# A change to a kernel

A Trainium2 kernel in raw Bass. Each change is traced through the code before it is run; then its result is given, and at the end why.

## The inputs

From the reference program:

~~~python
kernel_name = 'mk_gnn_preln_d1_gnn_r8_fca230'
_drawn_inputs = setup_inputs
def setup_inputs(seed: int=0):
    np.random.seed(seed)
    _w = jnp.asarray
    def _rec_inputs():
        import jax
        import jax.numpy as jnp
        _gk = jax.random.key(seed)
        x = -0.000202 + 1 * jax.random.normal(jax.random.fold_in(_gk, 1), (6250, 64), jnp.float32)
        _s = jax.random.randint(jax.random.fold_in(_gk, 2), (100000,), 0, 6250, jnp.int32)
        _d = jax.random.randint(jax.random.fold_in(_gk, 3), (100000,), 0, 6250, jnp.int32)
        _loop = jnp.arange(6250, dtype=jnp.int32)
        src = jnp.concatenate([_s, _d, _loop])
        dst = jnp.concatenate([_d, _s, _loop])
        _o = jnp.argsort(dst, stable=True)
        src = src[_o]
        dst = dst[_o]
        edge_attr_64 = -5.16925e-05 + 1.00005 * jax.random.normal(jax.random.fold_in(_gk, 11), (206250, 64), jnp.float32)
        return (x, src, dst, edge_attr_64)
    x, src, dst, edge_attr_64 = _rec_inputs()
    def _L0_gnn_setup():
        import jax, jax.numpy as jnp
        import numpy as np
        N_NODES = 12500
        N_EDGES = 200000
        D = 64
        key = jax.random.key(seed)
        ks = jax.random.split(key, 7)
        x = jax.random.normal(ks[0], (N_NODES, D), dtype=jnp.float32)
        edge_index = jax.random.randint(ks[1], (2, N_EDGES), 0, N_NODES, dtype=jnp.int64)
        edge_attr = jax.random.normal(ks[2], (N_EDGES, D), dtype=jnp.float32)
        s = 1.0 / np.sqrt(D)
        W1 = jax.random.normal(ks[3], (D, D), dtype=jnp.float32) * s
        b1 = jnp.zeros((D,), dtype=jnp.float32)
        W2 = jax.random.normal(ks[4], (D, D), dtype=jnp.float32) * s
        b2 = jnp.zeros((D,), dtype=jnp.float32)
        return {'x': x, 'edge_index': edge_index, 'edge_attr': edge_attr, 'W1': W1, 'b1': b1, 'W2': W2, 'b2': b2}
    _L0_gnn_all = _L0_gnn_setup()
    _L0_gnn_in = {k: v for k, v in _L0_gnn_all.items() if k in ('W1', 'b1', 'W2', 'b2')}
    del _L0_gnn_all
    return {'x': x, 'src': src, 'dst': dst, 'edge_attr_64': edge_attr_64, 'L0_gnn_W1': _L0_gnn_in['W1'], 'L0_gnn_b1': _L0_gnn_in['b1'], 'L0_gnn_W2': _L0_gnn_in['W2'], 'L0_gnn_b2': _L0_gnn_in['b2']}
def setup_inputs(seed=0):
    import zlib
    import numpy as np
    out = dict(_drawn_inputs(seed))
    spreads = {'L0_gnn_b1': (0.0, 0.8), 'L0_gnn_b2': (0.0, 0.8)}
    factors = {}
    for name, (base, spread) in spreads.items():
        noise = np.random.default_rng([zlib.crc32(name.encode()), seed]).standard_normal(out[name].shape)
        drawn = base * np.exp(spread * noise) if base else spread * noise
        out[name] = jnp.asarray(drawn.astype(out[name].dtype))
    for name, factor in factors.items():
        out[name] = (out[name] * factor).astype(out[name].dtype)
    return out
~~~

## The kernel

This version passes the check below. Parts that the changes do not touch are left out, as marked.

~~~python
from contextlib import ExitStack
import numpy as np
import concourse.bass as bass
from concourse import mybir
from concourse.alu_op_type import AluOpType as ALU
ACT = mybir.ActivationFunctionType
F32 = mybir.dt.float32
I32 = mybir.dt.int32
AX_X = mybir.AxisListType.X
P = 128
D = 64
EPS = 1e-5
N_NODES = 6250
N_EDGES = 206250
NODES_PER_PART = -(-N_NODES // P)
NODES_PAD = NODES_PER_PART * P
GROUP = 7
N_GROUPS = NODES_PER_PART // GROUP
assert N_GROUPS * GROUP == NODES_PER_PART
TILES_PER_CHUNK = 13
CHUNK = TILES_PER_CHUNK * P
N_CHUNKS = -(-N_EDGES // CHUNK)
EDGES_PAD = N_CHUNKS * CHUNK
SLOTS = 4
PAIR = 2
PAIRS = SLOTS // PAIR
TURNS = N_CHUNKS // SLOTS
assert TURNS * SLOTS == N_CHUNKS
STEP = round(P * N_NODES / N_EDGES)
MARGIN = 2 * STEP
SPAN = 5 * STEP
WIN = (TILES_PER_CHUNK - 1) * STEP + SPAN
AGG_COLS = MARGIN + NODES_PAD + WIN
BLOCK = 64
N_BLOCKS = NODES_PAD // BLOCK
BANK = 512
TURN_ROWS = (4, GROUP - 4)
FIRST_HALF = 4
POOL_CENTRES = (1, 3, 5)
STEP_COLS = GROUP * P // 2
EARLY_GROUPS = N_GROUPS - 1
EARLY_NODES = EARLY_GROUPS * GROUP * P
LAST_ROWS = 3
PARTS = [range(g * GROUP, (g + 1) * GROUP) for g in range(EARLY_GROUPS)] + \
    [range(EARLY_GROUPS * GROUP, NODES_PER_PART - LAST_ROWS), range(NODES_PER_PART - LAST_ROWS, NODES_PER_PART)]
PENULT = EARLY_GROUPS
LAST = PENULT + 1
LAST_NODES = PARTS[LAST][0] * P
LAST_CHUNK = -(-LAST_NODES * N_EDGES // (N_NODES * CHUNK)) + 4
STEPS = [(part, start, start + STEP_COLS) for part in range(EARLY_GROUPS) for start in (0, STEP_COLS)] + \
    [(part, 0, len(PARTS[part]) * P) for part in (PENULT, LAST)]
EARLY_CHUNK = -(-EARLY_NODES * N_EDGES // (N_NODES * CHUNK)) + 4
EARLY_TURNS = range(28, TURNS)
assert SLOTS * EARLY_TURNS[0] <= EARLY_CHUNK + 2
PE_TILES = (4, 4, 4, 4)
PE_FIRST = (3, 4, 4, 4)
PE_LAST = ((4, 4, 4, 4), (3, 4, 3, 4), (3, 3, 2, 2))
PE_MAX = max(PE_TILES)
PE_TURN = sum(PE_TILES)
assert PE_FIRST[-1] == PE_TILES[-1] and PE_MAX == max(*PE_FIRST, *PE_LAST[0], *PE_LAST[1], *PE_LAST[2])
CAND = GROUP
KEY_BLOCKS = N_GROUPS
CAND_BANKS = 4
F16 = mybir.dt.float16
BF16 = mybir.dt.bfloat16
SCALE = 2048.0
assert D ** 0.5 * SCALE < 65504
ROUND = 1.5 * 2.0 ** 23
def pe_tiles(t, u):
    if isinstance(t, int):
        return PE_FIRST[u] if t == 0 else PE_LAST[t - EARLY_TURNS[0]][u] if t in EARLY_TURNS else PE_TILES[u]
    return PE_TILES[u]
def pool_tiles(t, u):
    return TILES_PER_CHUNK - pe_tiles(t, u)
def pe_before(t, u, i=0):
    if isinstance(t, int):
        return sum(pe_tiles(c // SLOTS, c % SLOTS) for c in range(t * SLOTS + u)) + i
    return t * PE_TURN + (sum(PE_FIRST) - PE_TURN + sum(PE_TILES[:u]) + i)
def pool_through(t, u):
    if isinstance(t, int):
        return sum(pool_tiles(k, u) for k in range(t + 1))
    return t * pool_tiles(1, u) + pool_tiles(0, u)
def cand_bank(t, u, i):
    if isinstance(t, int) and t == 0:
        return (sum(PE_FIRST[:u]) + i + PE_TURN - sum(PE_FIRST)) % CAND_BANKS
    if isinstance(t, int) and t in EARLY_TURNS:
        return (pe_before(t, u, i) - pe_before(EARLY_TURNS[0], 0)) % CAND_BANKS
    return (sum(PE_TILES[:u]) + i) % CAND_BANKS
def bank_uses_before(t, u, i):
    if isinstance(t, int):
        used = [pe_before(k // SLOTS, k % SLOTS, j) + 1 for k in range(t * SLOTS + u + 1)
                for j in range(pe_tiles(k // SLOTS, k % SLOTS))
                if (k < t * SLOTS + u or j < i) and cand_bank(k // SLOTS, k % SLOTS, j) == cand_bank(t, u, i)]
        return used[-1] if used else None
    place = sum(PE_TILES[:u]) + i
    same = [q for q in range(place) if q % CAND_BANKS == place % CAND_BANKS]
    if same:
        return pe_before(t, 0, same[-1] + 1)
    return pe_before(t, 0, [q for q in range(PE_TURN) if q % CAND_BANKS == place % CAND_BANKS][-1] + 1 - PE_TURN)
EARLY_AT = EARLY_CHUNK + 5
assert EARLY_AT + EARLY_GROUPS < N_CHUNKS and N_CHUNKS - SLOTS < LAST_CHUNK < N_CHUNKS
def early_first(c):
    return c - EARLY_AT if 0 <= c - EARLY_AT < EARLY_GROUPS else None
PENULT_STEP, LAST_STEP = len(STEPS) - 2, len(STEPS) - 1
def steps_through(part):
    return sum(p <= part for p, _, _ in STEPS)
def early_second(c):
    return early_first(c - 1)
def build(nc, x_rows, x_cols, src_t, src_keys, src_cands, dst_t, base_t, edges_t, w1, b1, w2, b2, out):
    h_table = nc.dram_tensor("h_table", [NODES_PAD, D], F32, kind="Internal").ap()
    h_store = h_table.rearrange("(a p b) d -> p a (b d)", a=N_GROUPS, p=P)
    key_table = nc.dram_tensor("key_table", [P, P * PE_MAX], F16, kind="Internal").ap()
    with ExitStack() as ctx:
        def sb(name, shape, dt=F32):
            return ctx.enter_context(nc.sbuf_tensor(name, shape, dt))
        def sem(name):
            return ctx.enter_context(nc.semaphore(name))
# ... lines 118 to 157 left out
        gath = [sb(f"gath{u}", [P, TILES_PER_CHUNK, D]) for u in range(SLOTS)]
        msg = [sb(f"msg{u}", [P, TILES_PER_CHUNK, D]) for u in range(SLOTS)]
        onehot = [sb(f"onehot{u}", [P, TILES_PER_CHUNK, WIN]) for u in range(SLOTS)]
        src_k = sb("src_k", [P, P * PE_MAX], I32)
        key_h = sb("key_h", [P, P * PE_MAX], F16)
# ... lines 163 to 165 left out
        key_iota = sb("key_iota", [P, KEY_BLOCKS])
        table_hi = sb("table_hi", [P, KEY_BLOCKS, D, CAND], F16)
        table_lo = sb("table_lo", [P, KEY_BLOCKS, D, CAND], F16)
        key_pair = [sb(f"key_pair{h}", [P, PAIR, P * PE_MAX], F16) for h in range(PAIRS)]
        key = [key_pair[u // PAIR][:, u % PAIR, :] for u in range(SLOTS)]
        keyhot = [sb(f"keyhot{i}", [P, KEY_BLOCKS, P * PE_MAX], F16) for i in range(2)]
        quot_k = [keyhot[0][:, 2 * i:2 * i + 2, :].rearrange("p a e -> p (a e)").bitcast(F32) for i in range(2)]
        scratch = x_sq[:, :, :].rearrange("p j d -> p (j d)")[:, 0:4 * N_CHUNKS * PE_MAX]
        src_cf, quot_c0, quot_c1, cand = [
            scratch[:, i * N_CHUNKS * PE_MAX:(i + 1) * N_CHUNKS * PE_MAX].rearrange("p (c r) -> p c r", r=PE_MAX)
            for i in range(4)]
        picked = [sb(f"picked{i}", [P, D, CAND]) for i in range(PE_MAX)]
        agg = sb("agg", [D, AGG_COLS])
        w1_sb = sb("w1_sb", [D, D])
        w2_sb = sb("w2_sb", [D + 1, D])
        b1_sb = sb("b1_sb", [D, 1])
        stray, stray_lo = [
            done.rearrange("p a b -> p (a b)")[:, 0:N_CHUNKS * TILES_PER_CHUNK]
            .rearrange("p (c r) -> p c r", r=TILES_PER_CHUNK) for done in (out_sb[:, :, :], cand_mask[:, :, :])]
        stray_rel = sb("stray_rel", [P, TILES_PER_CHUNK])
        stray_hot = keyhot[0][:, 0:4, :].rearrange("p a e -> p (a e)")[:, 0:2 * TILES_PER_CHUNK * BLOCK].bitcast(F32) \
            .rearrange("p (r w) -> p r w", w=BLOCK)
        ps = [ctx.enter_context(nc.psum_tensor(f"ps{i}", [P, BANK], F32)) for i in range(4)]
        ps_cand = [ctx.enter_context(nc.psum_tensor(f"ps_cand{i}", [P, BANK], F32)) for i in range(CAND_BANKS)]
        x_loaded = [sem(f"x_loaded{g}") for g in range(N_GROUPS)]
        meta_loaded = sem("meta_loaded")
        keys_loaded = sem("keys_loaded")
        dve_sums = sem("dve_sums")
        places_made = sem("places_made")
        masks_made = sem("masks_made")
        ones_made = sem("ones_made")
        weights_loaded = sem("weights_loaded")
        consts_made = sem("consts_made")
        iota_made = sem("iota_made")
        zeros_made = sem("zeros_made")
        place_step = sem("place_step")
        ident_made = sem("ident_made")
        mean_ready = sem("mean_ready")
        centred_by_pool = sem("centred_by_pool")
        dve_step = sem("dve_step")
        centred = sem("centred")
        squared = sem("squared")
        summed_sq = sem("summed_sq")
        std_ready = sem("std_ready")
        h_ready = sem("h_ready")
        h_stored = sem("h_stored")
        turned = sem("turned")
        turned_copied = sem("turned_copied")
# ... lines 214 to 232 left out
        scattered = sem("scattered")
        accumulated = sem("accumulated")
        g_free = sem("g_free")
        g_idx_loaded = sem("g_idx_loaded")
# ... lines 237 to 243 left out
        g_step = sem("g_step")
        g_accumulated = sem("g_accumulated")
        layer1_done = sem("layer1_done")
        z1_ready = sem("z1_ready")
# ... lines 248 to 255 left out
        def gather_rows(u, tiles, signal, released=None):
            for r in range(tiles):
                if released is not None and r in released:
                    nc.gpsimd.wait_ge(cands_ready, released[r])
                    nc.gpsimd.sem_inc(slot_taken, 1)
                nc.gpsimd.indirect_dma_start(
                    out=gath[u][:, r, :], out_offset=None, in_=h_table,
                    in_offset=bass.IndirectOffsetOnAxis(ap=idx[u][:, r:r + 1], axis=0),
                ).then_inc(signal, 16)
        def window_hots(u):
            flat = onehot[u][:, :, :].rearrange("p r w -> p (r w)")
            def hots(r, whole):
                if whole:
                    return flat[:, r * (WIN - STEP):r * (WIN - STEP) + WIN], slice(0, WIN)
                return onehot[u][:, r, 0:SPAN], slice(r * STEP, r * STEP + SPAN)
            return hots
        def stray_hots(r, whole):
            return stray_hot[:, r, :], slice(0, BLOCK)
        def first(t):
            return isinstance(t, int) and t == 0
        def back(t, u, n):
            return (t, u - n) if u >= n else (t - 1, u - n + SLOTS)
        def iota_grid(n):
            return iota_f[:, 0:n].unsqueeze(1).to_broadcast([P, TILES_PER_CHUNK, n])
        def scatter(u, hots, bank, signal):
            for r in range(TILES_PER_CHUNK):
                hot, cols = hots(r, r in (0, TILES_PER_CHUNK - 1))
                last = nc.tensor.matmul(bank[0:D, cols], msg[u][:, r, :], hot, start=(r == 0),
                                        stop=(r == TILES_PER_CHUNK - 1))
            last.then_inc(signal, 1)
        def message(u):
            return nc.scalar.activation(msg[u][:, :, :], edge_sum, ACT.Relu)
        def centre(engine, g):
            return engine.tensor_tensor(x_a[:, group_rows(g), :], x_a[:, group_rows(g), :],
                                        row_mean[:, group_rows(g)].unsqueeze(2).to_broadcast([P, GROUP, D]),
                                        ALU.subtract)
        def group_rows(g):
            return slice(g * GROUP, (g + 1) * GROUP)
        def first_layer(k, bank, done, last_read):
            part, start, stop = STEPS[k]
            node = MARGIN + PARTS[part][0] * P
            if last_read is not None:
                nc.tensor.wait_ge(*last_read)
            nc.tensor.matmul(bank[0:D, 0:stop - start], w1_sb[:, :], agg[:, node + start:node + stop],
                             start=True, stop=True).then_inc(done, 1)
        def first_relu(k, bank, done, ready):
            part, start, stop = STEPS[k]
            nc.scalar.wait_ge(done, k + 1)
            nc.scalar.activation(z1[0:D, part % 2, start:stop], bank[0:D, 0:stop - start], ACT.Relu,
                                 bias=b1_sb[:, 0:1]).then_inc(ready, 1)
        def second_layer(part, bank, ready, done, last_read):
            nc.tensor.wait_ge(ready, steps_through(part))
            if last_read is not None:
                nc.tensor.wait_ge(*last_read)
            for i in range(len(PARTS[part])):
                last = nc.tensor.matmul(bank[:, i * D:(i + 1) * D], z1[:, part % 2, i * P:(i + 1) * P],
                                        w2_sb[:, :], start=True, stop=True)
            last.then_inc(done, 1)
        def part_rows(part):
            return slice(PARTS[part][0], PARTS[part][-1] + 1)
        def add_residual(part, bank, done, ready):
            nc.vector.wait_ge(done, part + 1)
            nc.vector.tensor_tensor(out_sb[:, part_rows(part), :], x_b[:, part_rows(part), :],
                                    bank[:, 0:len(PARTS[part]) * D].rearrange("p (j d) -> p j d", d=D),
                                    ALU.add).then_inc(ready, 1)
        def store_out(part, ready, stored):
            nc.sync.wait_ge(ready, part + 1)
            nc.sync.dma_start(out[:, part_rows(part), :], out_sb[:, part_rows(part), :]).then_inc(stored, 16)
        block = ctx.enter_context(nc.Block())
        @block.sync
        def _(sp):
            sp.dma_start(src_k[:, :], src_keys).then_inc(keys_loaded, 16)
# ... lines 328 to 334 left out
            for h in range(PAIRS):
                sp.dma_start(key_pair[h][:, :, :].rearrange("p c e -> p (c e)"),
                             key_table[h * PAIR:(h + 1) * PAIR].rearrange("c e -> (c e)").partition_broadcast(P)
                             ).then_inc(key_loaded[h], 16)
            for g in range(N_GROUPS):
                sp.wait_ge(h_ready, g + 1)
                sp.dma_start(h_store[:, g, :], h_a[:, group_rows(g), :].rearrange("p b d -> p (b d)")
                             ).then_inc(h_stored, 16)
            for h in range(PAIRS):
                sp.dma_start(edge_pair[h][:, :, :, :], edges_t[:, h * PAIR:(h + 1) * PAIR, :, :]
                             ).then_inc(edge_loaded[h], 16)
            sp.dma_start(b1_sb[:, :], b1).then_inc(weights_loaded, 16)
            sp.dma_start(w1_sb[:, :], w1).then_inc(weights_loaded, 16)
            sp.dma_start(w2_sb[0:D, :], w2).then_inc(weights_loaded, 16)
            sp.dma_start(w2_sb[D:D + 1, :], b2).then_inc(weights_loaded, 16)
            sp.dma_start(x_b[:, :, :], x_cols).then_inc(weights_loaded, 16)
            def load_pair(t, h):
                rows = bass.ds(t * SLOTS + h * PAIR, PAIR)
                end = (h + 1) * PAIR
                sp.wait_ge(keyhot_ready, t * SLOTS + (end - SLOTS))
                sp.dma_start(key_pair[h][:, :, :].rearrange("p c e -> p (c e)"),
                             key_table[rows].rearrange("c e -> (c e)").partition_broadcast(P)
                             ).then_inc(key_loaded[h], 16)
                for u in range(h * PAIR, end):
                    sp.wait_ge(gathered[u], 16 * pool_through(t - 1, u) if isinstance(t, int) else
# ... lines 360 to 378 left out
                for part in range(LAST):
                    store_out(part, again_out, again_stored)
                sp.wait_ge(again_stored, 16 * LAST)
            store_out(LAST, out_ready, out_stored)
            sp.wait_ge(out_stored, 16 * len(PARTS))
        @block.gpsimd
        def _(pool):
            nc.gpsimd.iota(iota_i[:, :], [[1, P]], base=0, channel_multiplier=0).then_inc(iota_made, 1)
            nc.gpsimd.iota(iota_p[:, :], [[0, 1]], base=0, channel_multiplier=1).then_inc(iota_made, 1)
            nc.gpsimd.iota(key_iota_i[:, :], [[P, KEY_BLOCKS]], base=0, channel_multiplier=1).then_inc(iota_made, 1)
            nc.gpsimd.iota(tile_start[:, :], [[STEP, TILES_PER_CHUNK]], base=-MARGIN,
                           channel_multiplier=0).then_inc(iota_made, 1)
            pool.wait_ge(iota_made, 4)
            for g in POOL_CENTRES:
                pool.wait_ge(mean_ready, g + 1)
                centre(nc.gpsimd, g).then_inc(centred_by_pool, 1)
            pool.wait_ge(meta_loaded, 16 * 3)
            nc.gpsimd.tensor_tensor(rel_0[:, :, :], dst_i[:, :, :],
                                    base_i[:, :].unsqueeze(2).to_broadcast([P, N_CHUNKS, TILES_PER_CHUNK]),
                                    ALU.subtract).then_inc(place_step, 1)
            pool.wait_ge(place_step, 1)
            nc.gpsimd.tensor_tensor(rel[:, :, :], rel_0[:, :, :],
                                    tile_start[:, :].unsqueeze(1).to_broadcast([P, N_CHUNKS, TILES_PER_CHUNK]),
                                    ALU.subtract).then_inc(places_made, 1)
            pool.wait_ge(h_stored, 16 * N_GROUPS)
            for u in range(SLOTS):
                pool.wait_ge(idx_loaded[u // PAIR], 16)
                gather_rows(u, pool_tiles(0, u), gathered[u])
            def gather_chunk(t, u):
                pool.wait_ge(idx_loaded[u // PAIR], t * 16 + 16)
                pool.wait_ge(summed, t * SLOTS + (u + 1 - SLOTS))
                old_t, old_u = back(t, u, 2)
                n, m = pool_tiles(t, u), pe_tiles(old_t, old_u)
                gather_rows(u, n, gathered[u], {i * n // m: pe_before(old_t, old_u, i) + 1 for i in range(m)})
            with pool.Fori(1, EARLY_TURNS[0]) as t:
                for u in range(SLOTS):
                    gather_chunk(t, u)
            for t in EARLY_TURNS:
                for u in range(SLOTS):
                    gather_chunk(t, u)
            pool.wait_ge(flag_ready, 1)
            flag = pool.value_load(outside_i[0:1, 0:1], min_val=0, max_val=P)
            with pool.If(flag > 0):
                with pool.Fori(0, N_CHUNKS) as c:
                    pool.wait_ge(g_free, c + 1)
                    pool.wait_ge(g_idx_loaded, c * 16 + 16)
                    pool.sem_inc(slot_taken, 1)
                    gather_rows(0, TILES_PER_CHUNK, g_gathered)
        @block.scalar
        def _(act):
            for g in range(0, N_GROUPS, 2):
                act.dma_start(x_a[:, group_rows(g), :], x_rows[:, g, :, :]).then_inc(x_loaded[g], 16)
            act.dma_start(src_c[:, :, :], src_cands).then_inc(meta_loaded, 16)
            act.dma_start(dst_i[:, :, :], dst_t).then_inc(meta_loaded, 16)
            act.dma_start(base_i[:, :], base_t.partition_broadcast(P)).then_inc(meta_loaded, 16)
            act.wait_ge(consts_made, 1)
            nc.scalar.activation(root_seen[:, :], eps_col[:, :], ACT.Sqrt)
            for g in range(N_GROUPS):
                if g in POOL_CENTRES:
                    act.wait_ge(centred_by_pool, POOL_CENTRES.index(g) + 1)
                else:
                    act.wait_ge(centred, g + 1 - sum(k < g for k in POOL_CENTRES))
                nc.scalar.activation(x_sq[:, group_rows(g), :], x_a[:, group_rows(g), :], ACT.Square
                                     ).then_inc(squared, 1)
            for groups in (range(FIRST_HALF), range(FIRST_HALF, N_GROUPS)):
                j = slice(groups[0] * GROUP, (groups[-1] + 1) * GROUP)
                act.wait_ge(summed_sq, groups[-1] + 1)
                nc.scalar.activation(row_std[:, j], row_ssq[:, j], ACT.Sqrt, bias=eps_col[:, 0:1],
                                     scale=1.0 / D).then_inc(std_ready, 1)
            agg_rows = agg[0:D, MARGIN:MARGIN + NODES_PAD].rearrange("d (a p b) -> d a b p", a=N_GROUPS, b=GROUP)
            for g in range(N_GROUPS):
                act.wait_ge(h_ready, g + 1)
                nc.scalar.activation(table_hi[:, g, :, :], h_a[:, group_rows(g), :].rearrange("p b d -> p d b"),
                                     ACT.Copy, scale=SCALE).then_inc(table_hi_made, 1)
                for bank, n in enumerate(TURN_ROWS):
                    b = sum(TURN_ROWS[:bank])
                    act.wait_ge(turned, g * len(TURN_ROWS) + bank + 1)
                    nc.scalar.activation(agg_rows[:, g, b:b + n, :],
                                         ps[bank][0:D, 0:n * P].rearrange("d (b p) -> d b p", p=P),
                                         ACT.Copy).then_inc(turned_copied, 1)
            def round_chunk(t, u, between=None):
                act.wait_ge(summed, t * SLOTS + (u + 1))
                message(u).then_inc(msg_ready, 1)
                if between is not None:
                    for k in (2 * between, 2 * between + 1):
                        first_relu(k, ps[2 + k % 2], layer1_done, z1_ready)
            with act.Fori(0, EARLY_TURNS[0]) as t:
                for u in range(SLOTS):
                    round_chunk(t, u)
            act.wait_ge(table_made, N_GROUPS)
            act.wait_ge(masks_made, 1)
            nc.scalar.activation(z1[D:D + 1, :, :].rearrange("p k n -> p (k n)"),
                                 cand_mask[D:D + 1, :, :].rearrange("p t b -> p (t b)")[:, 0:4 * STEP_COLS],
                                 ACT.Copy, scale=0.0, bias=1.0).then_inc(ones_made, 1)
            act.wait_ge(weights_loaded, 16 * 5)
            for t in EARLY_TURNS:
                for u in range(SLOTS):
                    round_chunk(t, u, early_first(t * SLOTS + u + 1))
            first_relu(PENULT_STEP, ps[2], layer1_done, z1_ready)
            act.wait_ge(flag_ready, 1)
            flag = act.value_load(outside_i[0:1, 0:1], min_val=0, max_val=P)
            with act.If(flag > 0):
                with act.Fori(0, N_CHUNKS) as c:
                    act.wait_ge(g_summed, c + 1)
                    message(0).then_inc(g_msg, 1)
                for k in range(LAST_STEP):
                    first_relu(k, ps[k % 2], again_layer1, again_z1)
            first_relu(LAST_STEP, ps[2], layer1_done, z1_ready)
        @block.vector
        def _(dve):
            steps = [0]
            def then(ins):
                steps[0] += 1
                ins.then_inc(dve_step, 1)
                dve.wait_ge(dve_step, steps[0])
# ... lines 494 to 503 left out
            def quotient(out, steps_of, n):
                then(nc.vector.tensor_scalar(steps_of[0], n, 1.0 / CAND, -(CAND // 2) / CAND, ALU.mult, ALU.add))
                then(nc.vector.tensor_scalar(steps_of[1], steps_of[0], ROUND, None, ALU.add))
                return nc.vector.tensor_scalar(out, steps_of[1], -ROUND, None, ALU.add)
            dve.wait_ge(keys_loaded, 16)
            quotient(key_h[:, :], quot_k, src_k[:, :]).then_inc(keys_made, 1)
            def compare_keys(t, u):
                n = pe_tiles(t, u) * P
                dve.wait_ge(key_loaded[u // PAIR], t * 16 + 16)
                if u >= 2 or not first(t):
                    dve.wait_ge(cands_ready, pe_before(*back(t, u, 1)))
                for a in range(KEY_BLOCKS):
                    last = nc.vector.tensor_scalar(keyhot[u % 2][:, a, 0:n], key[u][:, P * PE_MAX - n:],
                                                   key_iota[:, a:a + 1], 1.0 / SCALE, ALU.is_equal, ALU.mult)
                last.then_inc(keyhot_ready, 1)
            def means(g):
                dve.wait_ge(dve_sums, g + 1)
                nc.vector.tensor_scalar(row_mean[:, group_rows(g)], row_sum[:, group_rows(g)], 1.0 / D, None,
                                        ALU.mult).then_inc(mean_ready, 1)
                if g not in POOL_CENTRES:
                    dve.wait_ge(mean_ready, g + 1)
                    centre(nc.vector, g).then_inc(centred, 1)
            for g in range(N_GROUPS):
                dve.wait_ge(x_loaded[g], 16)
                nc.vector.tensor_reduce(row_sum[:, group_rows(g)], x_a[:, group_rows(g), :], AX_X,
                                        ALU.add).then_inc(dve_sums, 1)
                if g >= 1:
                    means(g - 1)
            means(N_GROUPS - 1)
            for g in range(N_GROUPS):
                dve.wait_ge(squared, g + 1)
                nc.vector.tensor_reduce(row_ssq[:, group_rows(g)], x_sq[:, group_rows(g), :], AX_X,
                                        ALU.add).then_inc(summed_sq, 1)
            for half, groups in enumerate((range(FIRST_HALF), range(FIRST_HALF, N_GROUPS))):
                j = slice(groups[0] * GROUP, (groups[-1] + 1) * GROUP)
                dve.wait_ge(std_ready, half + 1)
                then(nc.vector.reciprocal(row_rstd[:, j], row_std[:, j]))
                for g in groups:
# ... lines 542 to 553 left out
            def candidate_masks(chunks):
                tiles = slice(chunks.start * PE_MAX, chunks.stop * PE_MAX)
                n = tiles.stop - tiles.start
                return nc.vector.tensor_tensor(cand_mask[:, tiles, :],
                                               cand[:, chunks, :].rearrange("p c r -> p (c r)").unsqueeze(2)
                                               .to_broadcast([P, n, CAND]),
                                               iota_f[:, 0:CAND].unsqueeze(1).to_broadcast([P, n, CAND]),
                                               ALU.is_equal)
            def candidate_numbers():
                then(nc.vector.tensor_copy(src_cf[:, :, :], src_c[:, :, :]))
                then(quotient(quot_c0[:, :, :], (quot_c0[:, :, :], quot_c1[:, :, :]), src_cf[:, :, :]))
                then(nc.vector.scalar_tensor_tensor(out=cand[:, :, :], in0=quot_c0[:, :, :], scalar=-float(CAND),
                                                    in1=src_cf[:, :, :], op0=ALU.mult, op1=ALU.add))
            def largest_place():
                then(nc.vector.tensor_reduce(rel_max[:, :], rel[:, :, :], mybir.AxisListType.XY, ALU.max))
            def smallest_place():
                then(nc.vector.tensor_reduce(rel_min[:, :], rel[:, :, :], mybir.AxisListType.XY, ALU.min))
# ... lines 571 to 583 left out
            def combine(t, u, between=None):
                c = t * SLOTS + u
                if u > 0 or not first(t):
                    dve.wait_ge(selected, pe_before(t, u))
                for i in range(pe_tiles(t, u)):
# ... lines 589 to 594 left out
                if between is not None:
                    add_residual(between, ps[3], layer2_done, out_ready)
                for i in range(pe_tiles(t, u)):
                    dve.wait_ge(masked, pe_before(t, u, i) + 1)
                    nc.vector.tensor_reduce(gath[u][:, pool_tiles(t, u) + i, :], picked[i][:, :, :], AX_X,
                                            ALU.add).then_inc(selected, 1)
                nc.vector.tensor_tensor(onehot[u][:, :, 0:SPAN], iota_grid(SPAN),
                                        rel[:, bass.ds(c, 1), :].rearrange("p c r -> p (c r)").unsqueeze(2)
                                        .to_broadcast([P, TILES_PER_CHUNK, SPAN]),
                                        ALU.is_equal).then_inc(onehot_ready, 1)
            def sum_edges(t, u):
                dve.wait_ge(edge_loaded[u // PAIR], t * 16 + 16)
                dve.wait_ge(gathered[u], 16 * pool_through(t, u) if isinstance(t, int) else
                            t * (16 * pool_tiles(1, u)) + 16 * pool_tiles(0, u))
                dve.wait_ge(selected, pe_before(t, u, pe_tiles(t, u)))
                if u > 0 or not first(t):
                    dve.wait_ge(msg_ready, t * SLOTS + u)
                nc.vector.tensor_tensor(edge_sum, gath[u][:, :, :], edge[u],
                                        ALU.add).then_inc(summed, 1)
            def window_base(t, u):
                return dve.value_load(base_i[0:1, bass.ds(t * SLOTS + u, 1)], min_val=0, max_val=N_NODES - 1)
            def accumulate(t, u, base=None):
                if base is None:
                    base = window_base(t, u)
                dve.wait_ge(scattered, t * SLOTS + u + 1)
                dve.wait_ge(accumulated, t * SLOTS + u + 1)
                nc.vector.tensor_tensor(agg[:, bass.ds(base, WIN)], agg[:, bass.ds(base, WIN)],
                                        ps[u % 2][0:D, 0:WIN], ALU.add).then_inc(accumulated, 1)
            def chunk(t, u, since=4, between=None):
                if since > 0:
                    compare_keys(t, u)
                if since >= 1:
                    combine(*back(t, u, 1), between)
                if since >= 2:
                    sum_edges(*back(t, u, 2))
                if since >= 4:
                    accumulate(*back(t, u, 4))
            dve.wait_ge(meta_loaded, 16 * 3)
            candidate_numbers()
            then(candidate_masks(slice(0, SLOTS)))
            dve.wait_ge(places_made, 1)
            compare_keys(0, 1)
            combine(0, 0)
            candidate_masks(slice(SLOTS, N_CHUNKS)).then_inc(masks_made, 1)
            chunk(0, 2, since=2)
            chunk(0, 3, since=3)
            nc.vector.memset(agg[0:D, 0:MARGIN], 0.0)
            dve.wait_ge(turned_copied, N_GROUPS * len(TURN_ROWS))
            nc.vector.memset(agg[0:D, MARGIN + NODES_PAD:], 0.0).then_inc(accumulated, 1)
            with dve.Fori(1, EARLY_TURNS[0]) as t:
                for u in range(SLOTS):
                    chunk(t, u)
            dve.wait_ge(weights_loaded, 16 * 5)
            for t in EARLY_TURNS:
                for u in range(SLOTS):
                    chunk(t, u, between=early_second(t * SLOTS + u - 1))
                    if t == EARLY_TURNS[0] and u < 3:
                        (largest_place, smallest_place, outside_edges)[u]()
                    if (t, u) == (EARLY_TURNS[0], 3):
                        dve.wait_ge(outside_counted, 1)
                        nc.vector.tensor_copy(outside_i[0:1, 0:1], ps[2][0:1, 0:1]).then_inc(flag_ready, 1)
            combine(TURNS - 1, SLOTS - 1)
            bases = [window_base(TURNS - 1, u) for u in range(SLOTS)]
            sum_edges(TURNS - 1, SLOTS - 2)
            sum_edges(TURNS - 1, SLOTS - 1)
            accumulate(TURNS - 1, 0, bases[0])
            accumulate(TURNS - 1, 1, bases[1])
            for u in range(2, SLOTS):
                accumulate(TURNS - 1, u, bases[u])
            dve.wait_ge(accumulated, 1 + N_CHUNKS)
            add_residual(PENULT, ps[3], layer2_done, out_ready)
            dve.wait_ge(flag_ready, 1)
            flag = dve.value_load(outside_i[0:1, 0:1], min_val=0, max_val=P)
            with dve.If(flag > 0):
# ... lines 669 to 674 left out
                nc.vector.scalar_tensor_tensor(out=stray_lo[:, :, :], in0=dst_i[:, :, :], scalar=1.0,
                                               in1=stray[:, :, :], op0=ALU.add, op1=ALU.mult).then_inc(g_step, 1)
                dve.wait_ge(g_step, 3)
                nc.vector.tensor_scalar(stray[:, :, :], stray_lo[:, :, :], -1.0, None, ALU.add).then_inc(g_step, 1)
                dve.wait_ge(g_step, 4)
                nc.vector.memset(stray_lo[:, 0, 0:1], 0.0).then_inc(g_free, 1)
                with dve.Fori(0, N_CHUNKS) as c:
# ... lines 682 to 685 left out
                    nc.vector.tensor_tensor(edge_sum, gath[0][:, :, :], edge[0],
                                            ALU.add).then_inc(g_summed, 1)
                    dve.wait_ge(g_msg, c + 1)
                    nc.vector.memset(stray_lo[:, 0, 0:1], 0.0).then_inc(g_free, 1)
                    with dve.Fori(0, N_BLOCKS) as b:
                        done = c * N_BLOCKS + b
                        dve.wait_ge(g_step, done + c + 5)
                        nc.vector.tensor_tensor(stray_hot, iota_grid(BLOCK),
                                                stray_rel[:, :].unsqueeze(2).to_broadcast([P, TILES_PER_CHUNK, BLOCK]),
                                                ALU.is_equal).then_inc(g_onehot, 1)
                        dve.wait_ge(g_onehot, done + 1)
                        nc.vector.tensor_scalar(stray_rel[:, :], stray_rel[:, :], -float(BLOCK), None,
                                                ALU.add).then_inc(g_step, 1)
                        dve.wait_ge(g_scattered, done + 1)
                        block = bass.ds(b * BLOCK + MARGIN, BLOCK)
                        nc.vector.tensor_tensor(agg[:, block], agg[:, block], ps[0][0:D, 0:BLOCK], ALU.add).then_inc(g_accumulated, 1)
                        dve.wait_ge(g_accumulated, done + 1)
                for part in range(LAST):
                    add_residual(part, ps[2 + part % 2], again_layer2, again_out)
            add_residual(LAST, ps[0], layer2_done, out_ready)
        @block.tensor
        def _(pe):
            def turn_h():
                pe.wait_ge(ident_made, 1)
                for g in range(N_GROUPS):
                    pe.wait_ge(h_ready, g + 1)
                    for bank, n in enumerate(TURN_ROWS):
                        if g >= 1:
                            pe.wait_ge(turned_copied, (g - 1) * len(TURN_ROWS) + bank + 1)
                        for i in range(n):
                            last = nc.tensor.transpose(ps[bank][0:D, i * P:(i + 1) * P],
                                                       h_a[:, g * GROUP + sum(TURN_ROWS[:bank]) + i, :], ident[:, :])
                        last.then_inc(turned, 1)
            def candidates(t, u, between=None):
                c = t * SLOTS + u
                pe.wait_ge(keyhot_ready, c + 1)
                for i in range(pe_tiles(t, u)):
                    if i == 1 and between is not None:
                        second_layer(between, ps[3], z1_ready, layer2_done, None)
                    bank = ps_cand[cand_bank(t, u, i)]
                    uses = bank_uses_before(t, u, i)
                    if uses is not None:
                        pe.wait_ge(masked, uses)
                    for a in range(KEY_BLOCKS):
                        if first(t) and u == 0 and i == 0:
                            pe.wait_ge(table_made, a + 1)
                        for half in (table_hi, table_lo):
                            last = nc.tensor.matmul(bank[:, 0:D * CAND], keyhot[u % 2][:, a, i * P:(i + 1) * P],
                                                    half[:, a, :, :].rearrange("p d b -> p (d b)"),
                                                    start=(a == 0 and half is table_hi),
                                                    stop=(a == KEY_BLOCKS - 1 and half is table_lo))
                    last.then_inc(cands_ready, 1)
            def scatter_chunk(t, u):
                c = t * SLOTS + u
                pe.wait_ge(onehot_ready, c + 1)
                if u >= 2 or not first(t):
                    pe.wait_ge(accumulated, c)
                pe.wait_ge(msg_ready, c + 1)
                scatter(u, window_hots(u), ps[u % 2], scattered)
            turn_h()
            candidates(0, 0)
            pe.wait_ge(zeros_made, SLOTS)
            candidates(0, 1)
            candidates(0, 2)
            pe.wait_ge(turned_copied, N_GROUPS * len(TURN_ROWS))
            candidates(0, 3)
            scatter_chunk(0, 0)
            with pe.Fori(1, EARLY_TURNS[0]) as t:
                for u in range(SLOTS):
                    candidates(t, u)
                    scatter_chunk(*back(t, u, 3))
            for t in EARLY_TURNS:
                for u in range(SLOTS):
                    c = t * SLOTS + u
                    candidates(t, u, early_second(c))
                    scatter_chunk(*back(t, u, 3))
                    if (t, u) == (EARLY_TURNS[0], 2):
                        pe.wait_ge(outside_ready, 1)
                        nc.tensor.matmul(ps[2][0:1, 0:1], outside[:, :], ones_col[:, :], start=True,
                                         stop=True).then_inc(outside_counted, 1)
                    g = early_first(c)
                    if g == 0:
                        pe.wait_ge(accumulated, 1 + EARLY_CHUNK)
                        pe.wait_ge(flag_ready, 1)
                        pe.wait_ge(weights_loaded, 16 * 5)
                        pe.wait_ge(ones_made, 1)
                    if g is not None:
                        for k in (2 * g, 2 * g + 1):
                            first_layer(k, ps[2 + k % 2], layer1_done, (out_ready, g) if k % 2 and g else None)
            scatter_chunk(TURNS - 1, 1)
            pe.wait_ge(accumulated, 1 + LAST_CHUNK)
            first_layer(PENULT_STEP, ps[2], layer1_done, None)
            scatter_chunk(TURNS - 1, 2)
            scatter_chunk(TURNS - 1, 3)
            second_layer(PENULT, ps[3], z1_ready, layer2_done, (out_ready, EARLY_GROUPS))
            flag = pe.value_load(outside_i[0:1, 0:1], min_val=0, max_val=P)
            pe.wait_ge(accumulated, 1 + N_CHUNKS)
            with pe.If(flag > 0):
                with pe.Fori(0, N_CHUNKS) as c:
                    pe.wait_ge(g_msg, c + 1)
                    pe.sem_inc(g_begun, 1)
                    with pe.Fori(0, N_BLOCKS) as b:
                        pe.wait_ge(g_onehot, c * N_BLOCKS + b + 1)
                        scatter(0, stray_hots, ps[0], g_scattered)
                pe.wait_ge(g_accumulated, N_CHUNKS * N_BLOCKS)
                for part in range(LAST):
                    for k in range(steps_through(part - 1), steps_through(part)):
                        first_layer(k, ps[k % 2], again_layer1, (again_z1, k - 1) if k >= 2 else None)
                    second_layer(part, ps[2 + part % 2], again_z1, again_layer2,
                                 (again_out, part - 1) if part >= 2 else None)
                pe.wait_ge(again_z1, LAST_STEP)
                pe.wait_ge(again_out, LAST)
            first_layer(LAST_STEP, ps[2], layer1_done, None)
            second_layer(LAST, ps[0], z1_ready, layer2_done, None)
def kernel(x, src, dst, edge_attr_64, L0_gnn_W1, L0_gnn_b1, L0_gnn_W2, L0_gnn_b2):
    from concourse import bacc
# ... lines 802 to 829 left out
    args = [nc.dram_tensor(name, a.shape, mybir.dt.from_np(a.dtype), kind="ExternalInput").ap()
            for name, a in arrays.items()]
    args.append(nc.dram_tensor("out", [P, NODES_PER_PART, D], F32, kind="ExternalOutput").ap())
# ... lines 833 to 836 left out
~~~

## The check

Each version is built for the chip and then run in the instruction-level simulator with its race detector on. The run must end, and the outputs must be finite and agree with the reference within bounds. A version can fail by a data race, a semaphore race, a deadlock, NaN or inf, wrong values, a read of memory that it has not written, or a refusal by the build. The simulator fills memory that was never written with NaN and refuses most reads of bytes that still belong to an earlier tile.

## Change 1, to the kernel above

~~~diff
--- before.py
+++ after.py
@@ -175,8 +175,8 @@
             scratch[:, i * N_CHUNKS * PE_MAX:(i + 1) * N_CHUNKS * PE_MAX].rearrange("p (c r) -> p c r", r=PE_MAX)
             for i in range(4)]
         picked = [sb(f"picked{i}", [P, D, CAND]) for i in range(PE_MAX)]
-        agg = sb("agg", [D, AGG_COLS])
-        w1_sb = sb("w1_sb", [D, D])
+        agg = sb("agg", [2 * D, AGG_COLS])
+        w1_sb = sb("w1_sb", [2 * D, D])
         w2_sb = sb("w2_sb", [D + 1, D])
         b1_sb = sb("b1_sb", [D, 1])
         stray, stray_lo = [
@@ -198,6 +198,7 @@
         consts_made = sem("consts_made")
         iota_made = sem("iota_made")
         zeros_made = sem("zeros_made")
+        odd_half_zeroed = sem("odd_half_zeroed")
         place_step = sem("place_step")
         ident_made = sem("ident_made")
         mean_ready = sem("mean_ready")
@@ -279,9 +280,11 @@
             return iota_f[:, 0:n].unsqueeze(1).to_broadcast([P, TILES_PER_CHUNK, n])
         def scatter(u, hots, bank, signal):
             for r in range(TILES_PER_CHUNK):
-                hot, cols = hots(r, r in (0, TILES_PER_CHUNK - 1))
-                last = nc.tensor.matmul(bank[0:D, cols], msg[u][:, r, :], hot, start=(r == 0),
-                                        stop=(r == TILES_PER_CHUNK - 1))
+                ends = r < 2 or r >= TILES_PER_CHUNK - 2
+                half = slice(r % 2 * D, r % 2 * D + D)
+                hot, cols = hots(r, ends)
+                last = nc.tensor.matmul(bank[half, cols], msg[u][:, r, :], hot, start=(r < 2),
+                                        stop=(r >= TILES_PER_CHUNK - 2))
             last.then_inc(signal, 1)
         def message(u):
             return nc.scalar.activation(msg[u][:, :, :], edge_sum, ACT.Relu)
@@ -344,7 +347,8 @@
                 sp.dma_start(edge_pair[h][:, :, :, :], edges_t[:, h * PAIR:(h + 1) * PAIR, :, :]
                              ).then_inc(edge_loaded[h], 16)
             sp.dma_start(b1_sb[:, :], b1).then_inc(weights_loaded, 16)
-            sp.dma_start(w1_sb[:, :], w1).then_inc(weights_loaded, 16)
+            for half in range(2):
+                sp.dma_start(w1_sb[half * D:(half + 1) * D, :], w1).then_inc(weights_loaded, 16)
             sp.dma_start(w2_sb[0:D, :], w2).then_inc(weights_loaded, 16)
             sp.dma_start(w2_sb[D:D + 1, :], b2).then_inc(weights_loaded, 16)
             sp.dma_start(x_b[:, :, :], x_cols).then_inc(weights_loaded, 16)
@@ -389,6 +393,8 @@
             nc.gpsimd.iota(tile_start[:, :], [[STEP, TILES_PER_CHUNK]], base=-MARGIN,
                            channel_multiplier=0).then_inc(iota_made, 1)
             pool.wait_ge(iota_made, 4)
+            nc.gpsimd.memset(agg[D:2 * D, :], 0.0).then_inc(odd_half_zeroed, 1)
+            pool.wait_ge(odd_half_zeroed, 1)
             for g in POOL_CENTRES:
                 pool.wait_ge(mean_ready, g + 1)
                 centre(nc.gpsimd, g).then_inc(centred_by_pool, 1)
@@ -470,7 +476,7 @@
             nc.scalar.activation(z1[D:D + 1, :, :].rearrange("p k n -> p (k n)"),
                                  cand_mask[D:D + 1, :, :].rearrange("p t b -> p (t b)")[:, 0:4 * STEP_COLS],
                                  ACT.Copy, scale=0.0, bias=1.0).then_inc(ones_made, 1)
-            act.wait_ge(weights_loaded, 16 * 5)
+            act.wait_ge(weights_loaded, 16 * 6)
             for t in EARLY_TURNS:
                 for u in range(SLOTS):
                     round_chunk(t, u, early_first(t * SLOTS + u + 1))
@@ -619,7 +625,7 @@
                 dve.wait_ge(scattered, t * SLOTS + u + 1)
                 dve.wait_ge(accumulated, t * SLOTS + u + 1)
                 nc.vector.tensor_tensor(agg[:, bass.ds(base, WIN)], agg[:, bass.ds(base, WIN)],
-                                        ps[u % 2][0:D, 0:WIN], ALU.add).then_inc(accumulated, 1)
+                                        ps[u % 2][:, 0:WIN], ALU.add).then_inc(accumulated, 1)
             def chunk(t, u, since=4, between=None):
                 if since > 0:
                     compare_keys(t, u)
@@ -638,13 +644,14 @@
             candidate_masks(slice(SLOTS, N_CHUNKS)).then_inc(masks_made, 1)
             chunk(0, 2, since=2)
             chunk(0, 3, since=3)
+            dve.wait_ge(odd_half_zeroed, 1)
             nc.vector.memset(agg[0:D, 0:MARGIN], 0.0)
             dve.wait_ge(turned_copied, N_GROUPS * len(TURN_ROWS))
             nc.vector.memset(agg[0:D, MARGIN + NODES_PAD:], 0.0).then_inc(accumulated, 1)
             with dve.Fori(1, EARLY_TURNS[0]) as t:
                 for u in range(SLOTS):
                     chunk(t, u)
-            dve.wait_ge(weights_loaded, 16 * 5)
+            dve.wait_ge(weights_loaded, 16 * 6)
             for t in EARLY_TURNS:
                 for u in range(SLOTS):
                     chunk(t, u, between=early_second(t * SLOTS + u - 1))
@@ -698,7 +705,7 @@
                                                 ALU.add).then_inc(g_step, 1)
                         dve.wait_ge(g_scattered, done + 1)
                         block = bass.ds(b * BLOCK + MARGIN, BLOCK)
-                        nc.vector.tensor_tensor(agg[:, block], agg[:, block], ps[0][0:D, 0:BLOCK], ALU.add).then_inc(g_accumulated, 1)
+                        nc.vector.tensor_tensor(agg[:, block], agg[:, block], ps[0][:, 0:BLOCK], ALU.add).then_inc(g_accumulated, 1)
                         dve.wait_ge(g_accumulated, done + 1)
                 for part in range(LAST):
                     add_residual(part, ps[2 + part % 2], again_layer2, again_out)
@@ -767,7 +774,7 @@
                     if g == 0:
                         pe.wait_ge(accumulated, 1 + EARLY_CHUNK)
                         pe.wait_ge(flag_ready, 1)
-                        pe.wait_ge(weights_loaded, 16 * 5)
+                        pe.wait_ge(weights_loaded, 16 * 6)
                         pe.wait_ge(ones_made, 1)
                     if g is not None:
                         for k in (2 * g, 2 * g + 1):
~~~

### Trace

1. Hunks in order.
 - `agg` and `w1_sb` go from 64 to 128 partitions.
 - A semaphore `odd_half_zeroed` is added.
 - `scatter` sends even r to partitions 0:64 and odd r to 64:128 of `bank`, with start on r<2, stop on r>=11 and whole-width hots on r=0,1,11,12.
 - SP loads `w1` twice, so `weights_loaded` receives six increments of 16.
 - Pool memsets `agg[D:2*D, :]` and waits for it.
 - ACT waits for `weights_loaded` 16*6.
 - `accumulate` adds `ps[u % 2][:, 0:WIN]`.
 - DVE waits for `odd_half_zeroed` before its margin memset.
 - DVE waits for 16*6.
 - The stray path adds `ps[0][:, 0:BLOCK]`.
 - PE waits for 16*6.

2. Constants. STEP = round(128*6250/206250) = round(3.88) = 4, MARGIN 8, SPAN 20, WIN = 12*4+20 = 68, NODES_PAD = 49*128 = 6272, AGG_COLS = 8+6272+68 = 6348. `agg` is 25392 bytes per partition in both versions. The allocator reserves a tensor's bytes on all 128 partitions even when it has fewer rows, so neither enlargement takes more space.

3. Does interleaving two accumulation groups in one bank lose a partial sum? r=0 writes partitions 0–63 with start, and r=1 writes 64–127 with start before the first group is finished. The Trainium skill's page "PSUM — Partial Sum Buffer" states that a first matmul clears the written bits over the bank times the 32-partition quadrants it writes, and that groups in different quadrants are independent. M=64 from partition 0 is quadrants 0 and 1; from partition 64 it is quadrants 2 and 3. The start at r=1 therefore leaves the bits of r=0 set, and r=2 (columns 8:28, lower half) adds.

4. Is every column initialised in each half? r=0 and r=1 are both whole, so columns 0:68 are overwritten in both halves by the start matmuls. Trips: r=2 lower 8:28, r=3 upper 12:32, r=6 lower 24:44, r=10 lower 40:60, r=11 upper 0:68 with stop, r=12 lower 0:68 with stop. Each half has one start and a full-width stop. `accumulate` reads 0:68 on 128 partitions, all written.

5. Are the whole hots for r=1 and r=11 aligned? `flat[:, r * (WIN - STEP):...]` gives 64:132 for r=1. Row 1 begins at flat 68, which is position 4 = STEP, as required. Positions 0:4 are row 0 columns 64:68. For r=11 the slice is 704:772; row 11 begins at 748, position 44 = 11*4. Positions 0:44 are row 10 columns 24:68, and the last four are row 11 columns 20:24. No slice leaves the 884-element row.

6. Are those filler elements zero? `combine` writes only `onehot[u][:, :, 0:SPAN]`. Before the change the fillers read were row 0 columns 20:68 and row 11 columns 20:68. New fillers are row 1 columns 20:64 and row 10 columns 24:68. PE waits on `zeros_made` for SLOTS = 4, one increment per slot, but the zeroing line is left out. Its extent is not visible; the count fits one fill per slot buffer, and nothing printed limits it to rows 0 and 11. This stays a residual uncertainty, not a finding.

7. Is the output at partition 64 legal? K is 128 and M is 64, with the operands starting at partition 0 and the output at 64. The skill's page "TensorE: Matmul & The Clock Gate" allows output starts at 0/32/64/96, the column tile following the start. Different column tiles may touch one bank at once; the forbidden case is different row tiles of one tiling mode writing one bank and quadrant at once, and both halves use all rows.

8. Does one increment on r=12 cover r=11 in the other half? The same page states that matmuls start and end in program order, so `last.then_inc(signal, 1)` on r=12 comes after r=11. For reuse, PE waits `accumulated >= c` before chunk c. The seed memset gives 1 and chunks 0 to c-2 give c-1, so bank `ps[u%2]`, last used by chunk c-2, has been read. For c=2 the value 2 means chunk 0 was read. For c=0, `turned_copied` has reached 14, clearing the transposes out of ps[0] and ps[1].

9. Who initialises the upper half of `agg`? Only `nc.gpsimd.memset(agg[D:2 * D, :], 0.0)`, covering all 6348 columns in SBUF, which GpSimd may write. DVE waits `odd_half_zeroed` 1 before `chunk(1, 0)`, where chunk 0 is first accumulated; every later add is behind that wait on the same engine and behind `accumulated`. PE's first read in `first_layer` waits `accumulated` 1+EARLY_CHUNK, whose increments come from DVE after that wait. ACT's `agg_rows` writes partitions 0:64, disjoint from the memset. The lower margin and tail keep their DVE memsets.

10. Could the new Pool wait form a cycle? The memset needs only the iotas. Pool's own wait is met by its memset; DVE's wait comes after means and h work that do not precede the memset. Pool then serves `centre` and the gathers. There is no cycle, only delay. One increment meets both waits.

11. Is layer 1 correct? `first_layer` contracts `w1_sb[:, :]` [128, 64] with `agg[:, ...]` on 128 partitions: W1 transposed times lower plus W1 transposed times upper. The lower holds h plus even tiles, the upper odd tiles; h enters once. Output remains `bank[0:D]`, so `first_relu` is unaffected. Only fp32 summation order changes.

12. Weight waits. b1, w1 twice, two w2 parts and `x_b` make six, 96 in total. ACT, DVE and PE all wait for 96, the full count. A remaining 80 would have been a partial wait; none is printed. `load_pair` is partly left out, so nothing is said of its unseen lines.

13. Do the DVE adds obey operand rules? `agg` starts at partition 0, `ps` at partition 0, one PSUM input, and output equals input in place. The added partitions follow the lower half's column windows, so the early `first_layer` reads are ordered after the adds of the earlier chunks by the same EARLY_CHUNK and LAST_CHUNK waits.

14. Stray path. `stray_hots` always spans 0:64, r=0 and r=1 start the halves, and `ps[0][:, 0:BLOCK]` is written in full. PE's next scatter waits `g_onehot`, issued after DVE's `g_accumulated` wait; after the loops PE waits for all `g_accumulated`. That closes the reuse of ps[0], whether or not the flag is set.

15. Weighing. No printed line yields a fault. The riskiest new access is the read of upper `agg` and upper PSUM in `accumulate`; `dve.wait_ge(odd_half_zeroed, 1)` closes the first, and the start at r=1 with whole columns closes the second. The remaining doubt is the unseen extent of the onehot zeroing. The forecast is a pass.

Verdict before the run: it passes the check (chance of passing: 83 in 100).

### Result

The version passed the check. It also gave the right result on a Trainium2 chip.

## Why change 1 passed

A near version failed with a data race:

~~~text
RaceCondition: Serialization hazard (Pool instruction with Q7 core 4 writing SBUF partitions 64-79 then Pool instruction with Q7 core 0 writing SBUF partitions 64-79): the earlier instruction is Pool instruction #9 and engine Pool is only synchronized with Pool instructions through #4 when the current instruction issues; two Q7 cores both reading, or both writing, the same 16 SBUF partitions at the same time can corrupt data and hang the Pool engine (seen on trn2 hardware). Make the Pool engine wait for the earlier instruction's completion before it issues the current one.
Earlier instruction:
[cut]
~~~

From that version to this one:

~~~diff
--- before.py
+++ after.py
@@ -393,6 +393,7 @@
             nc.gpsimd.iota(tile_start[:, :], [[STEP, TILES_PER_CHUNK]], base=-MARGIN,
                            channel_multiplier=0).then_inc(iota_made, 1)
+            pool.wait_ge(iota_made, 4)
             nc.gpsimd.memset(agg[D:2 * D, :], 0.0).then_inc(odd_half_zeroed, 1)
-            pool.wait_ge(iota_made, 4)
+            pool.wait_ge(odd_half_zeroed, 1)
             for g in POOL_CENTRES:
                 pool.wait_ge(mean_ready, g + 1)
~~~

The new Pool memset could break most easily against Pool's own neighbours. `agg[D:2 * D, :]` starts at partition 64, so Q7 cores are counted from there and core 0 writes partitions 64–79. In an instruction that starts at partition 0, core 4 serves those partitions.

The message states the rule: two Q7 cores both reading or both writing the same 16 partitions, with no completion wait between the instructions, is a hazard. The Trainium skill's GPSIMD page adds that consecutive Pool instructions are no barrier between cores.

In the near version the memset stood before `pool.wait_ge(iota_made, 4)`. Core 0 as later writer fits only the memset. The earlier instruction, #9 with core 4, is likely the last iota, into `tile_start`, since the message is cut. This version puts `pool.wait_ge(iota_made, 4)` in front of the memset, so all four iotas have completed.

The added `pool.wait_ge(odd_half_zeroed, 1)` closes the other side. Otherwise the `centre` instructions, whose operands start at 0, could have core 4 on partitions 64–79 while the memset's core 0 still writes there. That second pair was not run by itself.

The rest holds as well: the two halves of a bank lie in different quadrants, and each has one start matmul across all 68 columns.

The trace in hindsight. The pass was reached without its sharpest risk. Steps 3 and 4 settle the accumulation, and step 9 the memset against DVE and PE.

Step 10 looked at the Pool waits only for a cycle ("only delay"); it did not ask which Q7 cores write partitions 64–79 in the iotas, the memset and `centre`. Step 15 therefore named `accumulate` as the riskiest access.

Step 6 rested on the left-out zeroing of `onehot`; the pass settles that the newly read fillers gave no NaN and no wrong value beyond the bounds. Step 12 left `load_pair` open for the same reason. Step 14, the stray path, is argued from code; no printed result shows that it ran. Its last sentence credits waits that stand inside `with pe.If(flag > 0):`; with the flag unset it is `pe.wait_ge(accumulated, 1 + N_CHUNKS)` that closes the reuse of ps[0].

To carry over. When a GpSimd instruction on operands that start at a partition other than 0 is added, count its Q7 cores from that start.
